# A change to a kernel

A Trainium2 kernel in raw Bass for eight cores. Each change is traced through the code before it is run; then its result is given, and at the end why.

## The inputs

From the reference program:

~~~python
kernel_name = 'mk_decoder_preln_d2_seqx_r4_8ad909'
~~~

The reference program's inputs, by name, type and shape, before any split over the cores:

~~~text
x: float32 [16, 128, 256]
ctx_1024: float32 [16, 128, 256]
mask_S2_ff1: float32 [128]
mask_BxS2_bk0: bool [16, 128]
L0_attn_Wq: float32 [256, 256]
L0_attn_Wk: float32 [256, 256]
L0_attn_Wv: float32 [256, 256]
L0_attn_Wo: float32 [256, 256]
L0_attn_bo: float32 [256]
L0_attn_rel_emb: float32 [17]
L0_xattn_Wq: float32 [256, 256]
L0_xattn_bq: float32 [256]
L0_xattn_Wk: float32 [256, 256]
L0_xattn_bk: float32 [256]
L0_xattn_Wv: float32 [256, 256]
L0_xattn_bv: float32 [256]
L0_xattn_Wo: float32 [256, 256]
L0_xattn_bo: float32 [256]
L0_ffn_gate_w: float32 [16, 256]
L0_ffn_w_gate_up: float32 [16, 256, 256]
L0_ffn_w_down: float32 [16, 128, 256]
L0_ffn_shared_w_gate: float32 [704, 256]
L0_ffn_shared_w_up: float32 [704, 256]
L0_ffn_shared_w_down: float32 [256, 704]
L0_ffn_shared_gate_w: float32 [1, 256]
L1_attn_Wq: float32 [256, 256]
L1_attn_Wk: float32 [256, 256]
L1_attn_Wv: float32 [512, 256]
L1_attn_Wg: float32 [512, 256]
L1_attn_Wgk1: float32 [32, 256]
L1_attn_Wgk2: float32 [256, 32]
L1_attn_bgk2: float32 [256]
L1_attn_Wout: float32 [256, 512]
L1_attn_rms_w: float32 [128]
L1_xattn_Wq: float32 [256, 256]
L1_xattn_bq: float32 [256]
L1_xattn_Wk: float32 [256, 256]
L1_xattn_bk: float32 [256]
L1_xattn_Wo: float32 [256, 256]
L1_xattn_bo: float32 [256]
L1_ffn_weight: float32 [256, 256]
L1_ffn_alpha: float32 [1]
L1_ffn_bias: float32 [256]
~~~

## The kernel

This version passes the check below. Parts that the changes do not touch are left out, as marked.

~~~python
from contextlib import ExitStack
import numpy as np
import concourse.bass as bass
from concourse import mybir
F32 = mybir.dt.float32
F32R = mybir.dt.float32r
I32 = mybir.dt.int32
U8 = mybir.dt.uint8
ALU = mybir.AluOpType
ACT = mybir.ActivationFunctionType
AX = mybir.AxisListType.X
NCORES = 8
P = 128
NSEQ = 16
T = NSEQ // NCORES
D = 256
# ... lines 17 to 23 left out
EPS = 1e-5
# ... lines 25 to 32 left out
H1 = 4
DV = 512
# ... lines 35 to 50 left out
N_CONST = _lay(CONST_AT, (("ident", P), ("hmask", HC), ("par", 2), ("means", 2 * P), ("trim", P), ("tri16", NE * NE), ("ones", P)))
# ... lines 52 to 68 left out
g_qk_ps g_qk g_gk_ps g_gk g_z_ps g_v_ps g_v g_g_ps g_gate g_abs g_min g_exp g_ln g_cum g_dq g_dk0 g_dk1 g_eq g_ek
g_qx g_kx g_a_ps g_at g_o_ps g_sq g_ss_ps g_ve g_rr g_wo g_y g_out_ps g_acc0 g_acc1 atz
# ... lines 71 to 78 left out
def build(nc, A, out):
    with ExitStack() as ctx:
        def sb(name, shape, dt=F32):
            return ctx.enter_context(nc.sbuf_tensor("on_chip_" + name, shape, dt))
        S = {n: ctx.enter_context(nc.semaphore(n)) for n in SEMS}
        PS = ctx.enter_context(nc.psum_tensor("PS", [P, 8, 512], F32))
# ... lines 85 to 112 left out
        l_wo = carve(late, 3072, DV // P, D)
# ... lines 114 to 123 left out
        ident, hmask, par, means, trim, ones = (const_of(n) for n in ("ident", "hmask", "par", "means", "trim", "ones"))
# ... lines 125 to 131 left out
        mhalf = sb("mhalf", [P, H1])
# ... lines 133 to 196 left out
        g_gate = slots(1536, DV)
        g_at = [part(base, 2, 2, P) for base in (5120, 7168)]
        g_sq = [part(base, H1, P) for base in (3072, 2048)]
        g_gk = [part(base, P) for base in (3584, 2560)]
        g_ss = [part(base, H1) for base in (3712, 2688)]
        g_rr = [part(base, H1) for base in (3720, 2696)]
# ... lines 203 to 270 left out
        def _(sp):
# ... lines 272 to 295 left out
            load(l_wo[:, :, :], "l_wo", "ld_gla")
# ... lines 297 to 308 left out
        def _(gp):
# ... lines 310 to 314 left out
            def bias(layer, t, what):
# ... lines 316 to 319 left out
                gp.tensor_tensor(X[:, t], X[:, t], row(what), ALU.add).then_inc(S["biased"], 1)
# ... lines 321 to 343 left out
            def keys_by_head(t, c):
                gp.wait_ge(S["x_k"], 1)
                gp.tensor_tensor(km[:, t, c * HC:(c + 1) * HC, :], over(kx[:, c, t, :], 1, HC), over(hmask, 2, P),
                                 ALU.mult).then_inc(S["km"], 1)
            def x_sum_low(t, q):
# ... lines 349 to 351 left out
                gp.tensor_tensor(scores_of(n, 2), pair[:, :, :, 0], pair[:, :, :, 1], ALU.add)\
                    .then_inc(S["x_sum_low"], 1)
            def x_levels(half):
                part = o2_part[:, half]
                gp.wait_ge(S["x_part"], half + 1)
                gp.tensor_tensor(part[:, :, 0], part[:, :, 0], part[:, :, 1], ALU.add).then_inc(S["x_ctx0"], 1)
                gp.wait_ge(S["x_ctx0"], 2 * half + 1)
                gp.tensor_tensor(cx[:, 0, half * P:(half + 1) * P].rearrange("p (h d) -> p h d", h=8), part[:, :, 0],
                                 part[:, :, 2], ALU.add).then_inc(S["x_ctx0"], 1)
# ... lines 361 to 425 left out
            def g_rms(t):
                gp.wait_ge(S["g_ve"], t + 1)
                gp.tensor_tensor(g_rr[t], g_ss[t], mhalf[:, :], ALU.pow).then_inc(S["g_rr"], 1)
# ... lines 429 to 446 left out
        def _(act):
# ... lines 448 to 682 left out
            def g_silu(t):
                act.wait_ge(S["g_g_ps"], t + 1)
                act.activation(g_gate[t], PS[:, t, :], ACT.Silu).then_inc(S["g_gate"], 1)
            def g_squares(t):
                for n in range(2):
                    act.wait_ge(S["g_o_ps"], 2 * t + n + 1)
                    if n:
                        act.wait_ge(S["g_y"], 2 * t + 1)
                    act.activation(g_sq[t][:, 2 * n:2 * n + 2], turned(t, n).rearrange("p (h t) -> p h t", h=2),
                                   ACT.Square).then_inc(S["g_sq"], 1)
# ... lines 693 to 737 left out
        def _(pe):
# ... lines 739 to 742 left out
            def keep_warm(n, bank=0, operand=ident):
                for _ in range(n):
                    pe.matmul(PS[:, bank, 0:P], operand, operand, start=True, stop=True)
# ... lines 746 to 910 left out
            keep_warm(16, 0, xq[:, 0, 0, :])
# ... lines 912 to 914 left out
            keep_warm(4, 0, xq[:, 0, 0, :])
# ... lines 916 to 998 left out
            keep_warm(6)
# ... lines 1000 to 1037 left out
                for t in range(T):
                    for i, (h, w) in enumerate(halves):
                        m = pe.matmul(down_sum(b, t), h[:, b % NW, t * P:(t + 1) * P], w[:, e % NDN],
                                      start=(i == 0), stop=(i == len(halves) - 1))
                m.then_inc(S["d_ps"], 1)
            pe.wait_ge(S["ln_T"], nth(L_E, T - 1))
            pe.wait_ge(S["ld_router"], DMA)
            pe.wait_ge(S["m_k"], 1)
            for t in range(T):
                m = product(PS[:, 4, t * (NE + 1):(t + 1) * (NE + 1)], lambda c: xnT[:, c, t, :],
                            lambda c: gwT[:, c, :])
            m.then_inc(S["r_ps"], 1)
            gate_up(0)
            gate_up(1)
            for b in range(NB):
                if b + 2 < NB:
                    gate_up(b + 2)
                if b == NS:
                    pe.wait_ge(S["logits"], 1)
                    pe.wait_ge(S["w_step"], 1)
                if b == 3:
                    pe.wait_ge(S["w_tot"], 1)
                    pe.wait_ge(S["m_k"], 1)
                    pe.matmul(PS[:, 5, 0:1], ones, f_stat[:, 0:1], start=True, stop=True).then_inc(S["w_mean"], 1)
                if plain(b):
                    plain_down(b)
                else:
                    down(b)
            def g_gk1(t):
                pe.wait_ge(S["ld_gla"], 6 * DMA)
                pe.wait_ge(S["ln_T"], nth(L_G, t))
                product(PS[0:LR, t, 0:P], lambda c: l_gk1[:, c, :], lambda c: xnT[:, c, t, :])\
                    .then_inc(S["g_gk_ps"], 1)
            def g_qks(t):
                pe.wait_ge(S["ld_gla"], 6 * DMA)
                pe.wait_ge(S["ln_T"], nth(L_G, t))
                for n, w in enumerate((l_wq, l_wk)):
                    for oc in range(DC):
                        m = product(PS[:, 6 + t, n * D + oc * P:n * D + (oc + 1) * P],
                                    lambda c: w[:, c, oc * P:(oc + 1) * P], lambda c: xnT[:, c, t, :])
                m.then_inc(S["g_qk_ps"], 1)
            def g_z(t):
                pe.wait_ge(S["g_gk"], t + 1)
                if t:
                    pe.wait_ge(S["m_kq"], 1)
                else:
                    pe.wait_ge(S["m_hide"], 3)
                for oc in range(DC):
                    m = pe.matmul(PS[:, 2 + t, oc * P:(oc + 1) * P], l_gk2[:, oc * P:(oc + 1) * P],
                                  g_gk[t][0:LR, :], start=True, stop=True)
                m.then_inc(S["g_z_ps"], 1)
            def g_values(t):
                pe.wait_ge(S["ld_gla"], 6 * DMA)
                pe.wait_ge(S["ln_T"], nth(L_G, t))
                product(PS[:, 4 + t, :], lambda c: xnT[:, c, t, :], lambda c: l_wv[:, c, :]).then_inc(S["g_v_ps"], 1)
            def g_gates(t):
                pe.wait_ge(S["g_gk"], t + 1)
                for h in range(H1):
                    m = product(PS[:, t, h * P:(h + 1) * P], lambda c: l_wg[:, c, h * P:(h + 1) * P],
                                lambda c: xnT[:, c, t, :])
                m.then_inc(S["g_g_ps"], 1)
            def g_scores(t):
                pe.wait_ge(S["g_qk"], t + 1)
                pe.wait_ge(S["g_kx"], t + 1)
                pe.wait_ge(S["g_qx"], t + 1)
                for n in range(NCB):
                    w = CB * (n + 1)
                    for c in range(DC):
                        o = (c * NCB + n) * 2 * CB
                        m = pe.matmul(PS[0:w, 6 + t, o:o + 2 * CB], k_block(t, n)[:, c, :],
                                      g_qx[t][:, c, n].rearrange("p r t -> p (r t)"), start=True, stop=True)
                m.then_inc(S["g_a_ps"], 1)
            def g_attend(t):
                pe.wait_ge(S["g_at"], t + 1)
                pe.wait_ge(S["g_v"], t + 1)
                pe.wait_ge(S["g_min"], t + 1)
                for h in range(H1):
                    m = pe.matmul(turned(t, h // 2)[:, (h % 2) * P:(h % 2 + 1) * P], g_v[t][:, h * P:(h + 1) * P],
                                  g_at[t][:, h % 2, h // 2, :], start=True, stop=True)
                    if h % 2:
# ... lines 1118 to 1139 stand in the diff
                    m = product(PS[:, 3, oc * D:(oc + 1) * D], lambda c: m_wq[:, c, oc * P:(oc + 1) * P],
                                lambda c: mkT[:, c].rearrange("p t k -> p (t k)"))
                m.then_inc(S["m_kq_ps"], 1)
            def m_bias():
                pe.wait_ge(S["m_hide"], 2)
                product(PS[:, 2, 0:D], lambda c: m_nbq[:, c, :], lambda c: mkT[:, c].rearrange("p t k -> p (t k)"))\
                    .then_inc(S["m_kb_ps"], 1)
            def m_scores(t):
                pe.wait_ge(S["m_kq"], 1)
                pe.wait_ge(S["ln_T"], nth(L_M, t))
                product(PS[:, 2 + t, 0:P], lambda c: xnT[:, c, t, :], lambda c: m_kq[:, c, t, :])\
                    .then_inc(S["m_s_ps"], 1)
            def m_turn(t):
                pe.wait_ge(S["m_exp"], t + 1)
                pe.transpose(PS[:, 4 + t, P:2 * P], m_e[t], ident).then_inc(S["m_pT_ps"], 1)
            def m_attend(t):
                pe.wait_ge(S["m_v"], 1)
                pe.wait_ge(S["m_pT"], t + 1)
                pe.matmul(PS[:, 6 + t, D:2 * D], m_pT[t], m_v[:, t, :], start=True, stop=True).then_inc(S["m_o_ps"], 1)
            def f_out(t):
                pe.wait_ge(S["w_step"], 5)
                pe.wait_ge(S["ln_T"], nth(L_F, t))
                product(PS[:, 2 + t, 0:D], lambda c: xnT[:, c, t, :], lambda c: f_w[:, c, :]).then_inc(S["f_out_ps"], 1)
            def gap_warm(n):
                pe.wait_ge(S["acc"], NE - 1)
                keep_warm(n, 5)
            m_fold()
            m_bias()
            gap_warm(5)
            ln_T(L_G,0)
            gap_warm(4)
            ln_T(L_G,1)
            g_qks(0)
            g_gk1(0)
            g_gk1(1)
            g_z(0)
            g_z(1)
            g_gates(0)
            g_gates(1)
            g_qks(1)
            g_values(0)
            g_values(1)
            g_scores(0)
            g_scores(1)
            g_attend(0)
# ... lines 1185 to 1194 stand in the diff
            m_scores(1)
            m_turn(0)
            m_turn(1)
            m_attend(0)
            m_attend(1)
            keep_warm(1)
            keep_warm(2)
            keep_warm(1)
            keep_warm(0)
            ln_T(L_F,0)
            ln_T(L_F,1)
            f_out(0)
            f_out(1)
            keep_warm(2)
        @block.vector
        def _(dv):
            def ln_stats(layer, t):
                i = nth(layer, t) - 1
                if layer:
                    dv.wait_ge(S["x_done"], nth(layer - 1, t))
                dv.bn_stats(ln_st[:, i, :], X[:, t]).then_inc(S["ln_stats"], 1)
                dv.wait_ge(S["ln_stats"], i + 1)
                dv.bn_aggr(ln_mv[:, i, :], ln_st[:, i, :]).then_inc(S["ln_aggr"], 1)
                dv.wait_ge(S["ln_aggr"], i + 1)
                dv.tensor_scalar(ln_var[:, i:i + 1], ln_mv[:, i, 1:2], EPS, None, ALU.add).then_inc(S["ln_var"], 1)
            def ln_apply(layer, t):
                i = nth(layer, t) - 1
                dv.wait_ge(S["ln_rstd"], i + 1)
                dv.tensor_scalar(xn[:, t], X[:, t], ln_mv[:, i, 0:1], ln_rs[:, i:i + 1], ALU.subtract, ALU.mult)\
                    .then_inc(S["ln_xn"], 1)
            def norm(layer):
                for t in range(T):
                    ln_stats(layer, t)
                for t in range(T):
                    ln_apply(layer, t)
            def a_split(t):
                dv.wait_ge(S["ld_const"], 2 * DMA)
                dv.wait_ge(S["a_k_ps"], t + 1)
                dv.tensor_tensor(a_km[:, t], over(two(PS[:, 4 + t, 0:D]), 2, 2), over(over(par, 1, DC), 3, P), ALU.mult)\
                    .then_inc(S["a_kh"], 1)
            def a_lowest(t, g):
                dv.wait_ge(S["a_s_ps"], t + 1)
                dv.wait_ge(S["rel"], 1)
                for h in range(4 * g, 4 * g + 4):
                    k = dv.tensor_tensor_reduce(sc[:, t, h, :], a_score(t, h), nA[:, :], 1.0, -BIG, ALU.mult, ALU.max,
                                                top[:, t, h:h + 1])
                k.then_inc(S["a_top"], 1)
                if not by_pool(t, g):
                    dv.wait_ge(S["a_top"], t * 4 + g + 1)
                    dv.tensor_scalar(low[:, t, 4 * g:4 * g + 4], top[:, t, 4 * g:4 * g + 4], -float(HD) ** -0.5, None,
                                     ALU.mult).then_inc(S["a_low"], 1)
            def a_norm(t):
                dv.wait_ge(S["a_o_ps"], (t + 1) * 4)
                o = PS[:, own(t), 0:H0 * VW].rearrange("p (h d) -> p h d", h=H0)
                dv.reciprocal(o_inv[:, t].unsqueeze(2), o[:, :, HD:VW]).then_inc(S["a_inv"], 1)
                dv.wait_ge(S["a_inv"], t + 1)
                dv.tensor_tensor(cx[:, t].rearrange("p (h d) -> p h d", h=H0), o[:, :, 0:HD],
                                 over(o_inv[:, t], 2, HD), ALU.mult).then_inc(S["a_ctx"], 1)
            def a_add(t):
                dv.wait_ge(S["a_out_ps"], t + 1)
                dv.wait_ge(S["biased"], t + 1)
                dv.tensor_tensor(X[:, t], PS[:, own(t), D:2 * D], X[:, t], ALU.add).then_inc(S["x_done"], 1)
            def x_values():
                dv.wait_ge(S["filled"], 4)
                dv.wait_ge(S["vlow_filled"], 8)
                dv.wait_ge(S["ld_rows"], DMA)
                dv.wait_ge(S["x_v_ps"], 1)
                for t in range(T):
                    k = dv.tensor_tensor(vx[:, t, :, 0:HD], heads(PS[:, 2, t * D:(t + 1) * D]), heads(row("x_bv")),
                                         ALU.add)
                k.then_inc(S["x_v"], 1)
            def heads(ap):
                return ap.rearrange("p (h d) -> p h d", h=H0)
            def x_values_low():
                dv.wait_ge(S["vlow_filled"], 8)
                dv.wait_ge(S["x_vl_ps"], 1)
                for n, v in enumerate(vlow):
                    heads_at_once = 2 * (n + 1)
                    w = P // heads_at_once
                    means_of = PS[:, VL_BANK[n], :].rearrange("p (t g i d) -> p t g i d", t=T, g=H0 // heads_at_once,
# ... lines 1275 to 1279 left out
            def x_gate():
                dv.wait_ge(S["x_sig"], 2)
                dv.tensor_scalar(col("x_sm"), col("x_sm"), 1.0, None, ALU.add).then_inc(S["x_sigmoid"], 1)
# ... lines 1283 to 1285 left out
                dv.tensor_scalar(row("x_bo"), row("x_bo"), 2.0, col("x_sm"), ALU.mult, ALU.mult)\
                    .then_inc(S["x_bias"], 1)
            def x_pair(t, q):
# ... lines 1289 to 1293 left out
                dv.tensor_reduce(scores_of(n, 1), pair, AX, ALU.add).then_inc(S["x_sum"], 1)
# ... lines 1295 to 1306 left out
            def x_norm(t, half):
# ... lines 1308 to 1314 left out
                dv.tensor_tensor(o2_part[:, half], o[:, :, :, 0:HD], over(o2_inv[:, half], 3, HD), ALU.mult)\
# ... lines 1316 to 1319 left out
                dv.tensor_reduce(cx[:, t, half * P:(half + 1) * P].rearrange("p (h d) -> p h d", h=8),
                                 o2_part[:, half].rearrange("p h l d -> p h d l"), AX, ALU.add)\
                    .then_inc(S["x_ctx1"], 1)
            def x_add(t):
                dv.wait_ge(S["x_out_ps"], t + 1)
                dv.wait_ge(S["biased"], T + t + 1)
                dv.scalar_tensor_tensor(out=X[:, t], in0=PS[:, own(t), D:2 * D], scalar=col("x_sm"), in1=X[:, t],
                                        op0=ALU.mult, op1=ALU.add).then_inc(S["x_done"], 1)
# ... lines 1328 to 1397 left out
            def route():
# ... lines 1399 to 1410 left out
                for t in range(T):
                    k = dv.tensor_tensor(cmq[:, t], cmq[:, t], tri16, ALU.mult)
# ... lines 1413 to 1415 left out
                dv.tensor_tensor(cmp.rearrange("p a b c -> p (a b c)"), cmp.rearrange("p a b c -> p (a b c)"),
                                 cmq.rearrange("p a b c -> p (a b c)"), ALU.add).then_inc(S["ranked"], 1)
                yield
                dv.wait_ge(S["ranked"], T + 2)
                dv.tensor_reduce(rank[:, :, :], cmp, AX, ALU.add).then_inc(S["ranked"], 1)
# ... lines 1421 to 1423 left out
                dv.scalar_tensor_tensor(out=comb[:, :, 0:NE], in0=rank[:, :, :], scalar=2.0, in1=lg_exp[:, :, :],
                                        op0=ALU.is_lt, op1=ALU.mult).then_inc(S["selected"], 1)
                dv.wait_ge(S["expg"], 1)
                dv.tensor_scalar(comb[:, :, NE:NE + 1], comb[:, :, NE:NE + 1], 1.0, None, ALU.add)\
                    .then_inc(S["selected"], 1)
                dv.wait_ge(S["selected"], 1)
                dv.tensor_reduce(wsum[:, :], comb[:, :, 0:NE], AX, ALU.add).then_inc(S["selected"], 1)
# ... lines 1431 to 1436 left out
                dv.tensor_tensor(comb[:, :, 0:NE], comb[:, :, 0:NE], over(wsum[:, :], 2, NE), ALU.mult)\
                    .then_inc(S["comb"], 1)
                yield
            def ternary_step():
                dv.wait_ge(S["ld_m"], DMA)
                dv.tensor_reduce(f_stat[:, 0:1], f_w.rearrange("p c n -> p (c n)"), AX, ALU.add,
                                 apply_absolute_value=True).then_inc(S["w_tot"], 1)
            def ternary_limits():
                dv.wait_ge(S["w_mean"], 1)
                dv.tensor_scalar(f_stat[:, 1:2], PS[:, 5, 0:1], 1.0 / (D * D), 0.7, ALU.mult, ALU.mult)\
                    .then_inc(S["w_step"], 1)
                dv.wait_ge(S["w_step"], 1)
                dv.tensor_scalar(f_stat[:, 2:3], f_stat[:, 1:2], -1.0, None, ALU.mult).then_inc(S["w_step"], 1)
            def ternary():
# ... lines 1451 to 1457 left out
                dv.tensor_scalar(fw, fw, col("f_alpha"), None, ALU.mult).then_inc(S["w_step"], 1)
            def prepare():
                dv.wait_ge(S["ld_gla"], 6 * DMA)
                dv.tensor_scalar(l_wo[:, :, :], l_wo[:, :, :], col("l_rms"), None, ALU.mult).then_inc(S["g_wo"], 1)
                yield
                dv.tensor_scalar(m_hide.rearrange("p t k -> p (t k)"), pad4[:, :].bitcast(U8), BIG, None, ALU.mult)\
                    .then_inc(S["m_hide"], 1)
                for c in range(DC):
                    k = dv.tensor_scalar(m_nbq[:, c, :], ones, col("m_bq", c), -1.0, ALU.mult, ALU.mult)
                k.then_inc(S["m_hide"], 1)
                yield
            def e_hidden(b):
# ... lines 1470 to 1477 left out
                dv.tensor_tensor(hh[0:n, b % NH, :], ups, sg[up, b % NU, :], ALU.mult).then_inc(S["hh"], 1)
# ... lines 1479 to 1482 left out
            def e_add(b):
# ... lines 1484 to 1487 left out
                    dv.wait_ge(S["acc"], b - first)
                for t in range(T):
                    e = b - NS
                    ps = PS[:, 6 + t, 0:D] if b in (first, NB - 1) else PS[:, 4 + e % 2, t * D:(t + 1) * D]
                    w = NE if b == first else e
                    k = dv.scalar_tensor_tensor(out=X[:, t], in0=ps, scalar=comb[:, t, w:w + 1], in1=X[:, t],
                                                op0=ALU.mult, op1=ALU.add)
                    if b == NB - 1:
                        k.then_inc(S["x_done"], 1)
                if b < NB - 1:
                    k.then_inc(S["acc"], 1)
            dv.wait_ge(S["r_ps"], 1)
            dv.tensor_copy(lg[:, :, :], PS[:, 4, 0:T * (NE + 1)].rearrange("p (t e) -> p t e", t=T))\
                .then_inc(S["logits"], 1)
            routing, preparing = route(), prepare()
            next(routing)
            for b in range(NB):
                e_hidden(b)
                if b > NS:
                    e_add(b - 2)
                if b < NS:
                    next(routing)
                if b == NS - 1:
                    next(routing)
                if b in (NS + 3, NS + 5):
                    next(preparing)
                if not plain(b):
                    e_hidden_low(b)
                if b == 1:
                    ternary_step()
                if b == 4:
                    ternary_limits()
            e_add(NB - 2)
            e_add(NB - 1)
            def g_min(t):
                dv.wait_ge(S["g_abs"], t + 1)
                for c in range(DC):
                    k = dv.tensor_scalar(g_zb[t][:, c, :], PS[:, 2 + t, c * P:(c + 1) * P], col("l_bgk", c), 0.0,
                                         ALU.add, ALU.min)
                k.then_inc(S["g_min"], 1)
            def g_sums(t):
                dv.wait_ge(S["g_min"], t + 1)
                dv.wait_ge(S["g_ln"], t + 1)
                for c in range(DC):
                    k = dv.tensor_tensor_scan(g_t1[t][:, c, :], g_zb[t][:, c, :], g_t1[t][:, c, :], 0.0, ALU.add,
                                              ALU.subtract)
                k.then_inc(S["g_cum"], 1)
            def g_dq(t):
                cum = g_t1[t].rearrange("p c (n t) -> p c n t", n=NCB)
                dv.wait_ge(S["g_cum"], t + 1)
                dv.tensor_tensor(g_zb[t].rearrange("p c (n t) -> p c n t", n=NCB), cum,
                                 over(cum[:, :, :, CB // 2 - 1], 3, CB), ALU.subtract).then_inc(S["g_dq"], 1)
            def g_dk(t):
                key_decay(dv, t)
            def g_queries(t):
                dv.wait_ge(S["atz"], 2 * t + 2)
                dv.wait_ge(S["g_eq"], t + 1)
                dv.wait_ge(S["g_qk"], t + 1)
                for par in range(2):
                    r = slice(par * P // 2, (par + 1) * P // 2)
                    k = dv.scalar_tensor_tensor(
                        out=g_qx[t][r, :, :, par, :],
                        in0=g_qk[t][r, 0:DC, :].rearrange("p c (n t) -> p c n t", n=NCB),
                        scalar=float(D // H1) ** -0.5,
                        in1=g_zb[t][r].rearrange("p c (n t) -> p c n t", n=NCB), op0=ALU.mult, op1=ALU.mult)
                k.then_inc(S["g_qx"], 1)
            def g_keys(t):
                dv.wait_ge(S["g_qk"], t + 1)
                dv.wait_ge(S["g_ek"], t + 1)
                for n in range(NCB):
                    k = dv.tensor_tensor(k_block(t, n), k_block(t, n), g_qk[t][:, DC:2 * DC, 0:CB * (n + 1)], ALU.mult)
                k.then_inc(S["g_kx"], 1)
            def attended(t):
                dv.wait_ge(S["g_a_ps"], t + 1)
                for n in range(NCB):
                    w, t0 = CB * (n + 1), CB * n
                    blocks = PS[0:w, 6 + t, :].rearrange("p (c n r t) -> p c n r t", c=DC, n=NCB, r=2)
                    k = dv.copy_predicated(
                        g_at[t][0:w, :, :, t0:t0 + CB].rearrange("p r c t -> p c r t"),
                        over(over(trim[0:w, t0:t0 + CB], 1, 2), 1, DC).bitcast(I32), blocks[:, :, n])
# ... lines 1568 to 1574 stand in the diff
                for n in (1, 0):
                    if n == 0:
                        dv.wait_ge(S["g_sq"], 2 * t + 1)
                    gate = g_gate[t][:, n * D:(n + 1) * D]
                    dv.tensor_tensor(gate, turned(t, n), gate, ALU.mult).then_inc(S["g_y"], 1)
            def g_add(t, i):
                h = (i + 2) % H1
                dv.wait_ge(S["g_rr"], t + 1)
                dv.wait_ge(S["g_out_ps"], 2 * t + i // 2 + 1)
                if i:
                    dv.wait_ge(S[f"g_acc{t}"], i)
                dv.scalar_tensor_tensor(
                    out=X[:, t], in0=PS[:, (0 if h >= 2 else 6) + t, (h % 2) * D:(h % 2 + 1) * D],
                    scalar=g_rr[t][:, h:h + 1], in1=X[:, t], op0=ALU.mult, op1=ALU.add)\
                    .then_inc(S[f"g_acc{t}" if i < H1 - 1 else "x_done"], 1)
            def m_hidden():
                dv.wait_ge(S["m_hide"], 1)
                dv.wait_ge(S["m_kb_ps"], 1)
                hide = m_hide.rearrange("p t k -> p (t k)")
                dv.tensor_tensor(hide, PS[:, 2, 0:D], hide, ALU.add).then_inc(S["m_hide"], 1)
            def m_lowest(t):
                dv.wait_ge(S["m_hide"], 3)
                dv.wait_ge(S["m_s_ps"], t + 1)
                dv.tensor_tensor_reduce(m_s[t], PS[:, 2 + t, 0:P], m_hide[:, t], 1.0, BIG, ALU.add, ALU.min,
                                        m_low[:, t:t + 1]).then_inc(S["m_low"], 1)
            def m_norm(t):
                dv.wait_ge(S["m_exp"], t + 1)
                dv.reciprocal(m_inv[:, t:t + 1], m_sum[:, t:t + 1]).then_inc(S["m_inv"], 1)
            def m_add(t):
                dv.wait_ge(S["biased"], 2 * T + t + 1)
                dv.wait_ge(S["m_inv"], t + 1)
                dv.wait_ge(S["m_o_ps"], t + 1)
                dv.scalar_tensor_tensor(out=X[:, t], in0=PS[:, 6 + t, D:2 * D], scalar=m_inv[:, t:t + 1], in1=X[:, t],
                                        op0=ALU.mult, op1=ALU.add).then_inc(S["x_done"], 1)
            def f_center(t):
                i = nth(L_F, t) - 1
                dv.wait_ge(S["ln_aggr"], i + 1)
                dv.tensor_scalar(xn[:, t], X[:, t], ln_mv[:, i, 0:1], None, ALU.subtract).then_inc(S["ln_xn"], 1)
            def f_add(t):
                i = nth(L_F, t) - 1
                dv.wait_ge(S["ln_rstd"], i + 1)
                dv.wait_ge(S["biased"], 3 * T + t + 1)
                dv.wait_ge(S["f_out_ps"], t + 1)
                dv.scalar_tensor_tensor(out=X[:, t], in0=PS[:, 2 + t, 0:D], scalar=ln_rs[:, i:i + 1], in1=X[:, t],
                                        op0=ALU.mult, op1=ALU.add).then_inc(S["x_done"], 1)
            ln_stats(L_G,0)
            ln_stats(L_G,1)
            ln_apply(L_G,0)
            ln_apply(L_G,1)
            m_hidden()
            ternary()
            g_min(0)
            g_sums(0)
            g_dq(0)
            g_min(1)
            g_dk(0)
            g_sums(1)
            g_dq(1)
            g_queries(0)
            g_keys(0)
            g_keys(1)
            g_queries(1)
            attended(0)
            attended(1)
            gated(0)
            gated(1)
            mean_square(0)
            g_add(0,0)
            g_add(0,1)
            g_add(0,2)
            mean_square(1)
            g_add(0,3)
            ln_stats(L_M,0)
            g_add(1,0)
            g_add(1,1)
            g_add(1,2)
            g_add(1,3)
            ln_apply(L_M,0)
            ln_stats(L_M,1)
            ln_apply(L_M,1)
# ... lines 1655 to 1666 left out
def constants():
    p, k = np.arange(P)[:, None], np.arange(P)[None, :]
    e = np.arange(NE)
    pieces = {
# ... lines 1671 to 1676 left out
        "ones": np.ones((P, P)),
# ... lines 1678 to 1681 left out
def kernel(**inputs):
# ... lines 1683 to 1704 left out
    shared = {
# ... lines 1706 to 1719 left out
        "l_wo": in_rows(a["L1_attn_Wout"].T),
# ... lines 1721 to 1724 left out
    for core in range(NCORES):
# ... lines 1726 to 1740 left out
~~~

## The check

Each version is built for the chip and then run in the instruction-level simulator with its race detector on. The run must end, and the outputs must be finite and agree with the reference within bounds. A version can fail by a data race, a semaphore race, a deadlock, NaN or inf, wrong values, a read of memory that it has not written, or a refusal by the build. The simulator fills memory that was never written with NaN and refuses most reads of bytes that still belong to an earlier tile.

## Change 1, to the kernel above

~~~diff
--- before.py
+++ after.py
@@ -1118,22 +1118,19 @@
                         m.then_inc(S["g_o_ps"], 1)
             def g_sum(t):
                 pe.wait_ge(S["g_sq"], 2 * t + 2)
-                if t:
-                    pe.wait_ge(S["g_ve"], t)
                 for h in range(H1):
-                    m = pe.matmul(PS[:, 5, t * H1 + h:t * H1 + h + 1], g_sq[t][:, h, :], ones[:, 0:1], start=True,
+                    m = pe.matmul(PS[:, 4 + t, 2 * D - H1 + h:2 * D - H1 + h + 1], g_sq[t][:, h, :], ones[:, 0:1], start=True,
                                   stop=True)
                 m.then_inc(S["g_ss_ps"], 1)
-            def g_out(t):
+            def g_out(t, n):
                 pe.wait_ge(S["g_wo"], 1)
-                for n in (1, 0):
-                    pe.wait_ge(S["g_y"], 2 * t + 2 - n)
-                    if n == 0:
-                        pe.wait_ge(S["g_sq"], 2 * t + 2)
-                    for h in (2 * n, 2 * n + 1):
-                        m = pe.matmul(PS[:, (0 if n else 6) + t, (h % 2) * D:(h % 2 + 1) * D],
-                                      g_gate[t][:, h * P:(h + 1) * P], l_wo[:, h, :], start=True, stop=True)
-                    m.then_inc(S["g_out_ps"], 1)
+                pe.wait_ge(S["g_y"], 2 * t + 2 - n)
+                if n == 0:
+                    pe.wait_ge(S["g_sq"], 2 * t + 2)
+                for h in (2 * n, 2 * n + 1):
+                    m = pe.matmul(PS[:, (0 if n else 6) + t, (h % 2) * D:(h % 2 + 1) * D],
+                                  g_gate[t][:, h * P:(h + 1) * P], l_wo[:, h, :], start=True, stop=True)
+                m.then_inc(S["g_out_ps"], 1)
             def m_fold():
                 pe.wait_ge(S["m_k"], 1)
                 for oc in range(DC):
@@ -1185,10 +1182,12 @@
             keep_warm(0)
             g_attend(1)
             g_sum(0)
-            g_out(0)
+            g_out(0,1)
+            g_out(0,0)
             g_sum(1)
-            g_out(1)
-            keep_warm(14,4)
+            g_out(1,1)
+            g_out(1,0)
+            keep_warm(14,2)
             ln_T(L_M,0)
             ln_T(L_M,1)
             m_scores(0)
@@ -1568,7 +1567,7 @@
                 k.then_inc(S["g_at"], 1)
             def mean_square(t):
                 dv.wait_ge(S["g_ss_ps"], t + 1)
-                dv.tensor_scalar(g_ss[t], PS[:, 5, t * H1:(t + 1) * H1], 1.0 / P, EPS, ALU.mult, ALU.add).then_inc(S["g_ve"], 1)
+                dv.tensor_scalar(g_ss[t], PS[:, 4 + t, 2 * D - H1:2 * D], 1.0 / P, EPS, ALU.mult, ALU.add).then_inc(S["g_ve"], 1)
             def gated(t):
                 dv.wait_ge(S["g_o_ps"], 2 * t + 2)
                 dv.wait_ge(S["g_gate"], t + 1)
~~~

### Trace

1. The diff, hunk by hunk.
 - `g_sum(t)`: drops `if t: pe.wait_ge(S["g_ve"], t)`. Its output moves from bank 5, columns 4t..4t+3, to bank 4+t, columns 508..511 (`2 * D - H1 + h` with D=256, H1=4).
 - `g_out(t, n)`: the loop over n becomes an argument. Banks t and 6+t, semaphores `g_wo`, `g_y`, `g_sq`, `g_out_ps`.
 - PE schedule: `g_out(0,1)`, `g_out(0,0)`, then the same for t=1. `keep_warm(14,4)` becomes `keep_warm(14,2)`.
 - `mean_square(t)`: reads bank 4+t, columns 508..511.

2. The indices of writer and reader. The writer for h=0..3 covers 508:509, 509:510, 510:511 and 511:512. The reader takes `2 * D - H1:2 * D` = 508:512, in the same bank 4+t. All four columns fit in one 512-word fp32 bank, and each is written on all 128 partitions before `m.then_inc(S["g_ss_ps"], 1)`. The last of the four matmuls carries that increment, and the Trainium skill's TensorE page says matmuls start and complete in program order. `mean_square(t)` waits for `g_ss_ps` at 1, then 2. No unwritten word is read, and each word of the scalar input is fp32, legal for VectorE from PSUM.

3. Do the four `start=True` matmuls in one bank hurt each other? Each clears the bank's written-bits but not its data, and none of them accumulates onto an earlier one. The four columns are disjoint, so the sums of h=0..2 survive h=3.

4. What else lives in bank 4+t when `g_sum(t)` writes there? `g_values(t)` wrote all 512 columns of `PS[:, 4 + t, :]`. Its evacuation to `g_v[t]` ends with `g_v`; the evacuating line is left out. `g_attend(t)` holds `pe.wait_ge(S["g_v"], t + 1)` and reads the whole of `g_v[t]` over h=0..3. It stands on PE before `g_sum(t)`: `g_attend(0)`, `g_attend(1)`, `g_sum(0)`, ..., `g_sum(1)`. So the values in bank 4 and bank 5 have been consumed before columns 508..511 are overwritten.

5. Could `turned(t, n)` lie in bank 4+t? This matters: `gated(t)` with n=0 reads `turned(t, 0)` on VectorE after only `g_sq` 2t+1, while `g_sum(t)` waits for `g_sq` 2t+2 and not for `g_y` 2t+2. PE could then write the bank while VectorE reads it. The definition of `turned` is left out, but the printed lines of the passing version constrain it.
 - Bank 5 for t=1: the old `g_sum(0)` wrote bank 5 after `g_attend(1)`, with only `g_sq` at 2. ScalarE's `g_squares(1)`, n=0, needs just `g_o_ps` at 3 and reads `turned(1, 0)`. VectorE's `gated(1)`, n=1, reads `turned(1, 1)` likewise. Neither is ordered with that write, so a turned half in bank 5 would have collided in the version that passed.
 - Bank t: `g_out` for n=1 writes it after `g_y` 2t+1, while ScalarE may still square n=1 and VectorE may still gate n=0. So neither half is there.
 - What remains, as banks 2+t and 6+t, matches the waits: `g_attend` waits for `g_min`, whose reads are of bank 2+t, and for `g_at`, whose producer reads bank 6+t. `g_out` for n=0, into bank 6+t, waits for both `g_y` 2t+2 and `g_sq` 2t+2.
 The suspicion does not hold for a placement uniform in t.

6. The removed `g_ve` wait. It kept `g_sum(1)` from writing bank 5 while `mean_square(0)` read bank 5. Now `mean_square(0)` reads bank 4 and `g_sum(1)` writes bank 5, so the pair is on different banks. Did the wait order anything later? The next PE blocks are `g_out(1,1)` into bank 1, `g_out(1,0)` into bank 7, and `keep_warm` into bank 2; `mean_square(0)` touches none of these. `g_ve` still counts 1, 2 for `g_rms`, which waits for t+1.

7. The next PE writes into banks 4 and 5. `m_turn(t)` writes `PS[:, 4 + t, P:2 * P]` after `m_exp` t+1. That follows from `m_scores(t)`, `ln_T(L_M,t)`, the layer's statistics and `x_done` of `g_add(t, 3)`. `g_add(t, ·)` waits for `g_rr` t+1, and `g_rms(t)` for `g_ve` t+1, which `mean_square(t)` raises. So the chain closes for both t. The bank of `ln_T` is in left-out lines. `ln_apply(L_M,0)` on VectorE's strict FIFO stands behind all of `g_add(1, ·)`, hence behind `g_rr` at 2 and both `mean_square` reads.

8. `keep_warm(14,2)`: fourteen matmuls into `PS[:, 2, 0:P]` from `ident`. Bank 2 held z for t=0 (`g_min` waited for in `g_attend(0)`) and, by step 5, a turned half of t=0. Its readers finish with `g_sq` at 2 and `g_y` at 2; `g_out(0,0)` waits for both, earlier on PE. `m_hidden` read bank 2 before that: `g_z(0)` has `pe.wait_ge(S["m_hide"], 3)`. `g_add` reads banks 0, 1, 6 and 7 only. The next user is `m_scores(0)`, also PE, with its own fresh product over the same 0:P. The old bank 4 would have met `mean_square(0)`, so with PE's waits as they stand the move is needed, and bank 2 is free.

9. `g_out` counts. Calls (0,1), (0,0), (1,1), (1,0) wait for `g_y` at 1, 2, 3, 4, and the n=0 calls for `g_sq` at 2, 4. `gated` raises `g_y` in the order n=1, n=0, and `g_out_ps` climbs 1..4. `g_add(t, i)` waits for 2t+i//2+1, with h=2,3,0,1: first bank t, then bank 6+t. This is the same order as the former loop, and every call passes two arguments.

10. Circular waits? `g_sum(0)` needs `g_sq` 2, which needs `g_y` 1, from `gated(0)`. `g_sum(1)` needs `g_sq` 4, which needs `g_y` 3, from `gated(1)`; VectorE issues that before `mean_square(0)`. Nothing on this path now depends on PE work behind it, and one wait fewer cannot add a cycle.

11. Weighing: no fault is certain. The riskiest access is `g_sum(t)` writing bank 4+t, closed by `pe.wait_ge(S["g_v"], t + 1)` in `g_attend` for the old contents, and by the deduction that `turned` is not in that bank, whose defining line is unseen. The version is expected to pass.

Verdict before the run: it passes the check (chance of passing: 88 in 100).

### Result

The version passed the check.

## Why change 1 passed

A near version failed with a data race:

~~~text
PsumBankConflict: PSUM bank conflict (core 0): PE WRITE(PS) and the earlier DVE READ(PS) both use PSUM bank 4, partitions 0-31, and nothing orders them: the earlier instruction is DVE instruction #311 and engine PE is only synchronized with DVE instructions through #310.
Prior Instruction I-2585 : DVE TensorScalarPtr wait:S[g_ss_ps]>=1 out=[dt.float32@on_chip_work_set+3712:[[12288, 128], [1, 4]]] in=[dt.float32@PS_set+2556:[[4096, 128], [1, 4]], 0.0078125, 0.00001] op0=AluOpType.mult reverse0=False op1=AluOpType.add reverse1=False apply_transpose=False is_tensor_scalar_addr=False is_scalar_tensor_tensor=False is_tensor_tensor_scan=False negate_second_output=False  update:S[g_ve]++1
[cut]
~~~

From that version to this one:

~~~diff
--- before.py
+++ after.py
@@ -1188,5 +1188,5 @@
             g_out(1,1)
             g_out(1,0)
-            keep_warm(14,4)
+            keep_warm(14,2)
             ln_T(L_M,0)
             ln_T(L_M,1)
~~~

The easiest place to break was the warm-up behind `g_out(1,0)`. `mean_square(0)` now reads `PS[:, 4 + t, 2 * D - H1:2 * D]`, bank 4 for t=0, and the dropped `pe.wait_ge(S["g_ve"], t)` was what held PE behind that read.

The near version kept `keep_warm(14,4)`. Its message names the pair: a PE write and the DVE read at `PS_set+2556`, which is 4·512+508, with PE synchronized only through DVE #310. That fits `g_out(1,0)` waiting for `g_y` 4, the end of `gated(1)`, just ahead of `mean_square(0)` in VectorE's code order.

`keep_warm(14,2)` keeps the passing version right. The latest printed readers of bank 2 by name before it, `g_min(0)` and `m_hidden`, are ordered earlier on PE by `g_min` and `m_hide` waits. `g_out(0,0)` also waits for `g_y` 2 and `g_sq` 2, which covers the half of `turned(0, ·)` likely there.

The deciding rule, in the message and on the Trainium skill's PSUM page: two engines using one bank and quadrant must be ordered, even at different columns. `g_sum(1)` needs no `g_ve` now, because it writes bank 5 while `mean_square(0)` reads bank 4.

On a chip. No chip run of this version is shown, and a pass in the simulator leaves that open.

The trace in hindsight. Step 8 decided it: it said the old bank 4 "would have met `mean_square(0)`", and the near version's message shows exactly that.

Step 5 is false in "while ScalarE may still square n=1": `g_sum(t)` waits for `g_sq` 2t+2 on PE before `g_out`, so those squares are done. By that argument only the half n=0 is excluded from bank t, since `gated` reads it after `g_y` 2t+1. The exclusion of bank 5 stands.

Steps 5 and 8 place `turned` by inference from left-out lines, with uniformity in t assumed. Step 4 rests on an unseen evacuation and step 7 on the unseen wait of `ln_T` for `ln_apply`. The pass shows that the checker met no conflict there.

To carry over. When a PSUM result moves to another bank and a wait is dropped with it, check every later write to the new bank on the other engine, warm-up matmuls included, for a wait that covers the moved read.
